# A change to a kernel

A Trainium2 kernel in raw Bass. Each change is traced through the code before it is run; then its result is given, and at the end why.

## The inputs

From the reference program:

~~~python
kernel_name = 'mk_seq_preln_d2_jaxref_r8_b31a83'
~~~

The reference program's inputs, by name, type and shape:

~~~text
L0_attn_x: float32 [16, 256, 128]
L0_attn_Wqkv: float32 [128, 384]
L0_attn_bqkv: float32 [384]
L0_attn_Wout: float32 [128, 128]
L0_attn_bout: float32 [128]
L0_ffn_wf: float32 [128, 128]
L0_ffn_uf: float32 [128, 128]
L0_ffn_bf: float32 [128]
L0_ffn_wi: float32 [128, 128]
L0_ffn_ui: float32 [128, 128]
L0_ffn_bi: float32 [128]
L0_ffn_wc: float32 [128, 128]
L0_ffn_uc: float32 [128, 128]
L0_ffn_bc: float32 [128]
L0_ffn_wo: float32 [128, 128]
L0_ffn_uo: float32 [128, 128]
L0_ffn_bo: float32 [128]
L0_ffn_in_c: float32 [128]
L1_attn_w_qkv: float32 [384, 128]
L1_attn_w_out: float32 [128, 128]
L1_ffn_Wr: float32 [128, 16]
L1_ffn_br: float32 [16]
L1_ffn_W1: float32 [16, 128, 256]
L1_ffn_b1: float32 [16, 256]
L1_ffn_W2: float32 [16, 256, 128]
L1_ffn_b2: float32 [16, 128]
~~~

## The kernel

This version passes the check below. Parts that the changes do not touch are left out, as marked.

~~~python
from contextlib import ExitStack
import concourse.bass as bass
from concourse import mybir
F32 = mybir.dt.float32
BF16 = mybir.dt.bfloat16
I32 = mybir.dt.int32
U32 = mybir.dt.uint32
ALU = mybir.AluOpType
ACT = mybir.ActivationFunctionType
AX = mybir.AxisListType
P = 128
B = 16
S = 256
D = 128
H = 16
HD = D // H
TT = S // P
EPS = 1e-5
NG = 4
RING = 3
PARTS = 3
PAIRS = PARTS * PARTS * HD
# ... lines 23 to 30 stand in the diff
class Signal:
    def __init__(self, nc, ctx, name, per=1):
        self.sem = ctx.enter_context(nc.semaphore(name))
        self.per = per
    def at(self, b, part=None):
        value = b * self.per + (self.per if part is None else part)
        assert not isinstance(value, int) or value > 0
        return value
    def due(self, b, part=None):
        value = b * self.per + (self.per if part is None else part)
        return not isinstance(value, int) or value > 0
def steady(eng, t):
    eng.nop(nofuse=True)
def newton_steps(t, pool, root, mark, b):
    y, u, v = root[:, 0, :], root[:, 1, :], root[:, 3, :]
    j = 0
    for _ in range(NEWTON):
# ... lines 48 to 53 left out
        steady(pool, t)
# ... lines 55 to 58 left out
def constants(pool, t, w):
# ... lines 60 to 79 left out
    for step, (op, base, sign) in enumerate(((ALU.is_ge, 0, 1), (ALU.is_ge, HD - 1, -1))):
        m = w["kv_mask"][:, 0:D].rearrange("p (h d) -> p h d", d=HD)
        pool.affine_select(out=m, in_=m, compare_op=op, fill=0.0, base=base, pattern=[[-HD * sign, H], [0, HD]],
                           channel_multiplier=sign).then_inc(t["consts"].sem, 1)
        pool.affine_select(out=w["kv_mask"][:, D:D + H], in_=w["kv_mask"][:, D:D + H], compare_op=op, fill=0.0, base=base,
                           pattern=[[-HD * sign, H]], channel_multiplier=sign).then_inc(t["consts"].sem, 1)
        pool.wait_ge(t["consts"].sem, 5 + 2 * step)
def attention_and_recurrence(nc, ctx, t, out_dbg=None):
    def sb(name, shape, dt=F32):
        return ctx.enter_context(nc.sbuf_tensor(name, shape, dt))
    def sig(name, per=1):
        return Signal(nc, ctx, name, per)
    with ExitStack() as scope:
        def psum(name, cols=512):
            return scope.enter_context(nc.psum_tensor(name, [P, cols], F32))
        def tmp(name, shape, dt=F32):
            return scope.enter_context(nc.sbuf_tensor(name, shape, dt))
        X, XN2T, state = t["X"], t["XN2T"], t["state"]
        ident, ident16 = t["ident"], t["ident16"]
        Wqkv, Wout = tmp("Wqkv", [P, 3 * D]), tmp("Wout", [P, D])
        Wqk = tmp("Wqk", [P, 2, D])
        bqk, bqk_s = tmp("bqk", [P, 2]), tmp("bqk_s", [P, 2])
# ... lines 102 to 105 left out
        stats1, mv1 = [tmp(f"stats1_{r}", [P, TT, 6]) for r in range(RING)], [tmp(f"mv1_{r}", [P, TT, 2]) for r in range(RING)]
        stats2, mv2 = [tmp(f"stats2_{r}", [P, TT, 6]) for r in range(RING)], [tmp(f"mv2_{r}", [P, TT, 2]) for r in range(RING)]
        root1, root2 = [tmp(f"root1_{r}", [P, 5, TT]) for r in range(RING)], [tmp(f"root2_{r}", [P, 5, TT]) for r in range(RING)]
        xn1 = [tmp(f"xn1_{r}", [P, TT, D]) for r in range(RING)]
        xn1T = [tmp(f"xn1T_{r}", [P, S]) for r in range(RING)]
        qk = [tmp(f"qk_{r}", [P, 2, S]) for r in range(RING)]
        part = tmp("part", [P, 2, PARTS, S], BF16)
        rest = tmp("rest", [P, 2, S])
        QS = [tmp(f"QS_{r}", [P, H, S], BF16) for r in range(RING)]
        KS = [tmp(f"KS_{r}", [P, H, S], BF16) for r in range(RING)]
        V = [tmp(f"V_{r}", [P, TT, H, 32]) for r in range(RING)]
        negmax = tmp("negmax", [P, TT, H])
# ... lines 118 to 124 stand in the diff
        onT = tmp("onT", [P, S])
        xb = [tmp(f"xb_{r}", [P, TT, D]) for r in range(RING)]
        xn2 = [tmp(f"xn2_{r}", [P, TT, D]) for r in range(RING)]
# ... lines 128 to 130 left out
        p_exp = [psum(f"p_exp{i}", 1024) for i in range(2)]
        p_max = [psum(f"p_max{i}") for i in range(2)]
        p_out = psum("p_out")
        p_misc = psum("p_misc")
        scratch = [nc.dram_tensor(f"scratch_{r}", [2, PARTS, HD, H * S], BF16).ap() for r in range(RING)]
        x_in = [sig(f"x_in{i}") for i in range(3)]
        w_in = sig("w_in", 16 * (8 + HD))
        consts = t["consts"]
        turned = sig("turned", 2)
        setup_done, ones_set = sig("setup_done", 5), sig("ones_set", 2)
        stats_a = sig("stats_a", 4)
        seed_a = sig("seed_a", 3)
        newton_a = sig("newton_a", 4 * NEWTON)
        norm_a = sig("norm_a", 2)
        xnT_p = sig("xnT_p")
        xnT_s = sig("xnT_s")
        qk_p = sig("qk_p")
        qk_s = sig("qk_s", 4)
        v_p = sig("v_p")
        v_s = sig("v_s")
        split = sig("split", 3)
        parts_out = sig("parts_out", 16)
        stack_in = sig("stack_in", 16 * (1 + PARTS))
        max_p = sig("max_p", 16)
        max_s = sig("max_s", 16)
        msplit = sig("msplit", 5)
        maxT_p = sig("maxT_p")
# ... lines 158 to 161 left out
        pv_p = sig("pv_p", 8)
# ... lines 163 to 181 left out
        gc_s = sig("gc_s")
# ... lines 183 to 195 left out
        def active(n, lag):
            return not isinstance(n, int) or 0 <= n - lag < B
        def at(n, first):
            return isinstance(n, int) and n == first
        block = scope.enter_context(nc.Block())
        @block.sync
        def _(sp):
# ... lines 203 to 210 stand in the diff
            sp.dma_start(Wout[:, :], t["Wout"]).then_inc(w_in.sem, 16)
            sp.dma_start(gates_w[:, :, :], t["gates_w"]).then_inc(w_in.sem, 16)
            sp.dma_start(gates_u[:, :, :], t["gates_u"]).then_inc(w_in.sem, 16)
            sp.dma_start(gates_b[:, :], t["gates_b"]).then_inc(w_in.sem, 16)
            sp.dma_start(c_start[:, :], t["in_c"]).then_inc(w_in.sem, 16)
            sp.dma_start(X[:, 4:2 * B, :], xv[:, 4:2 * B, :]).then_inc(x_in[2].sem, 16)
            def iteration(n, r):
                for step in range(5):
                    for dst, src in t["w2_loads"][2 * step:2 * step + 2] if at(n, step + 1) else []:
# ... lines 220 to 227 stand in the diff
                        .then_inc(parts_out.sem, 16)
                if active(n, 1):
                    b, q = n - 1, (r - 1) % RING
                    sp.wait_ge(maxT_s.sem, maxT_s.at(b))
                    sp.wait_ge(stack_in.sem, stack_in.at(b))
                    for i in range(PARTS):
                        sp.dma_start(QS[q][PADDED + i:PADDED + i + 1, :, :], maxT[i * H:(i + 1) * H, :])\
                            .then_inc(maxrow_in.sem, 16)
                if active(n, -1):
                    b, q = n + 1, (r + 1) % RING
                    sp.wait_ge(parts_out.sem, parts_out.at(b))
                    if isinstance(n, int) and b < RING:
                        sp.wait_ge(ones_set.sem, ones_set.at(b))
                    if score_p.due(b - RING):
                        sp.wait_ge(score_p.sem, score_p.at(b - RING))
                    keys = scratch[q][1].rearrange("k (d o) c -> (k d) o c", o=1)
                    sp.dma_start(KS[q][0:PAIRS, :, :], keys.broadcast_to([ROWS_IN, PARTS, H * S])).then_inc(stack_in.sem, 16)
                    for k in range(PARTS):
                        sp.dma_start(QS[q][k * ROWS_IN:(k + 1) * ROWS_IN, :, :], scratch[q][0].rearrange("m d c -> d m c")).then_inc(stack_in.sem, 16)
                steady(sp, t)
            pipeline(sp, iteration)
        @block.gpsimd
        def _(pool):
            constants(pool, t, t["w2"])
            def setup():
                pool.wait_ge(w_in.sem, w_in.at(0))
                pool.tensor_scalar(bqk_s[:, :], bqk[:, :], SCALE, None, ALU.mult).then_inc(setup_done.sem, 1)
                pool.memset(zeros[:, :], 0.0).then_inc(setup_done.sem, 1)
                pool.tensor_scalar(gates_uh[:, :, :], gates_u[:, :, :], 0.5, None, ALU.mult).then_inc(setup_done.sem, 1)
                pool.tensor_scalar(gates_bh[:, :], gates_b[:, :], 0.5, None, ALU.mult).then_inc(setup_done.sem, 1)
                pool.wait_ge(setup_done.sem, 4)
                pool.tensor_scalar(state[:, :], zeros[:, :], c_start[:, 0:1], 2.0, ALU.add, ALU.mult)\
                    .then_inc(setup_done.sem, 1)
            def layer_norm(b, mv, root, dst, nw, nm):
                wide = lambda m: m.rearrange("p (i o) -> p i o", o=1).broadcast_to([P, TT, D])
                pool.wait_ge(nw.sem, nw.at(b))
                steady(pool, t)
                pool.tensor_tensor(dst[:, :, :], X[:, bass.ds(2 * b, 2), :], wide(mv[:, :, 0]), ALU.subtract).then_inc(nm.sem, 1)
                pool.wait_ge(nm.sem, nm.at(b, 1))
# ... lines 267 to 280 stand in the diff
                    pool.wait_ge(qk_s.sem, qk_s.at(b))
                    if parts_out.due(b - 1):
                        pool.wait_ge(parts_out.sem, parts_out.at(b - 1))
                    pool.tensor_tensor(rest[:, :, :], qk[q][:, :, :], part[:, :, 0, :], ALU.subtract).then_inc(split.sem, 1)
                    pool.wait_ge(split.sem, split.at(b, 1))
                    steady(pool, t)
# ... lines 287 to 292 stand in the diff
                        pool.wait_ge(x1_s.sem, x1_s.at(b - RING))
                    steady(pool, t)
# ... lines 295 to 297 left out
                if active(n, 3):
                    b, q = n - 3, (r - 3) % RING
                    pool.wait_ge(seed_b.sem, seed_b.at(b))
                    newton(root2[q], newton_b, b)
                    if xn2T_p.due(b - RING):
                        pool.wait_ge(xn2T_p.sem, xn2T_p.at(b - RING))
                    layer_norm(b, mv2[q], root2[q], xn2[q], newton_b, norm_b)
            pipeline(pool, iteration)
        @block.vector
        def _(dve):
            for r in range(RING):
                dve.memset(V[r][:, :, :, :], 0.0).then_inc(t["v_set"].sem, 1)
            dve.wait_ge(t["v_set"].sem, 3)
            for r in range(RING):
                dve.memset(V[r][:, :, :, HD:HD + 1], 1.0).then_inc(t["v_set"].sem, 1)
            dve.wait_ge(t["v_set"].sem, 6)
            def layer_stats(b, stats, mv, root, st, sd, prev_norm):
                steady(dve, t)
# ... lines 316 to 319 left out
                for i in range(TT):
                    dve.wait_ge(st.sem, st.at(b, 1 + i))
                    steady(dve, t)
# ... lines 323 to 331 left out
            def row_max(b, u):
                i, hp = u // 8, u % 8
                dve.wait_ge(max_p.sem, max_p.at(b, u + 1))
                if u == 0:
                    if msplit.due(b - 1):
                        dve.wait_ge(msplit.sem, msplit.at(b - 1))
                dve.tensor_reduce(negmax[:, i, 2 * hp:2 * hp + 2], p_max[u % 2][:, :].rearrange("p (h k) -> p h k", h=2),
                                  AX.X, ALU.max, negate=True).then_inc(max_s.sem, 1)
            def split_max(b):
# ... lines 341 to 346 left out
                dve.tensor_tensor(maxrest[:, :, :], negmax[:, :, :], hs[0], ALU.subtract).then_inc(msplit.sem, 1)
# ... lines 348 to 350 left out
                dve.tensor_tensor(hs[2], maxrest[:, :, :], hs[1], ALU.subtract).then_inc(msplit.sem, 2)
            def step_cell(b):
# ... lines 353 to 357 left out
                dve.wait_ge(gc_s.sem, gc_s.at(b))
# ... lines 359 to 363 left out
            def quotient(b, i):
# ... lines 365 to 367 left out
                heads = p_misc[:, :].rearrange("p (h c) -> p h c", c=32)
                dve.reciprocal(rz[:, i, :], heads[:, :, HD]).then_inc(rz_s.sem, 1)
                dve.wait_ge(rz_s.sem, rz_s.at(b, i + 1))
                dve.tensor_tensor(on[:, i, :].rearrange("p (h d) -> p h d", d=HD), heads[:, :, 0:HD],
                                  rz[:, i, :].rearrange("p (h o) -> p h o", o=1).broadcast_to([P, H, HD]), ALU.mult)\
                    .then_inc(on_s.sem, 1)
            def iteration(n, r):
# ... lines 375 to 408 stand in the diff
                        dve.wait_ge(x1_s.sem, x1_s.at(b))
                        layer_stats(b, stats2[q], mv2[q], root2[q], stats_b, seed_b, norm_b)
                    if s == 3 and active(n, 3):
                        quotient(n - 3, 1)
                    if s == 0 and active(n, 5):
                        step_cell(n - 5)
# ... lines 415 to 423 stand in the diff
                               ACT.Copy).then_inc(turned.sem, 1)
            def iteration(n, r):
                for s in range(8):
                    if s == 0 and active(n, -1):
                        b, q = n + 1, (r + 1) % RING
                        act.wait_ge(xnT_p.sem, xnT_p.at(b))
                        if v_p.due(b - RING):
                            act.wait_ge(v_p.sem, v_p.at(b - RING))
                        act.activation(xn1T[q][:, :], p_misc[:, 0:S], ACT.Copy).then_inc(xnT_s.sem, 1)
                    if s == 1 and active(n, -1):
                        b, q = n + 1, (r + 1) % RING
                        act.wait_ge(qk_p.sem, qk_p.at(b))
                        if parts_out.due(b - 1):
                            act.wait_ge(parts_out.sem, parts_out.at(b - 1))
                        if split.due(b - 1):
                            act.wait_ge(split.sem, split.at(b - 1))
                        if at(b, 0):
                            act.wait_ge(setup_done.sem, 1)
                        for j, sc in enumerate((SCALE, 1.0)):
                            for dst in (qk[q][:, j, :], part[:, j, 0, :]):
                                act.activation(dst, p_misc[:, j * S:(j + 1) * S], ACT.Identity,
                                               bias=(bqk_s if j == 0 else bqk)[:, j:j + 1], scale=sc).then_inc(qk_s.sem, 1)
                    if s == 4 and active(n, 3):
                        b = n - 3
                        act.wait_ge(onT_p.sem, onT_p.at(b))
                        if proj_p.due(b - 1):
                            act.wait_ge(proj_p.sem, proj_p.at(b - 1))
                        act.activation(onT[:, :], p_misc[:, 0:S], ACT.Copy).then_inc(onT_s.sem, 1)
                    if s == 5 and active(n, 4):
# ... lines 453 to 456 left out
                        act.activation(xn2T[:, :], p_misc[:, 0:S], ACT.Copy).then_inc(xn2T_s.sem, 1)
                        act.activation(XN2T[:, b, :], p_misc[:, 0:S], ACT.Copy).then_inc(xn2T_k.sem, 1)
                    if s == 6 and active(n, 1):
# ... lines 460 to 463 left out
                        act.activation(maxT[:, :], p_misc[0:PARTS * H, 0:S // 2].bitcast(BF16), ACT.Copy).then_inc(maxT_s.sem, 1)
                    if s == 7 and active(n, 4):
# ... lines 466 to 469 left out
                        for j in range(2):
                            act.activation(gate[:, j, :], p_misc[:, j * S:(j + 1) * S], ACT.Tanh, bias=gates_bh[:, j:j + 1], scale=0.5)\
                                .then_inc(gfi_s.sem, 1)
                    if active(n, 2):
# ... lines 474 to 482 stand in the diff
                    if s == 0 and active(n, 3):
                        copy_out(n - 3, r, 3)
                    if s == 7 and active(n, 4):
                        b = n - 4
                        act.wait_ge(gc_p.sem, gc_p.at(b))
                        act.activation(gate[:, 2, :], p_misc[:, 0:S], ACT.Tanh, bias=gates_b[:, 2:3]).then_inc(gc_s.sem, 1)
            def copy_out(b, q, g):
                act.wait_ge(pv_p.sem, pv_p.at(b, 2 * g + 2))
# ... lines 491 to 493 left out
                act.activation(OT[q][:, g, :], p_out[:, 0:S], ACT.Copy).then_inc(OT_s.sem, 1)
            pipeline(act, iteration)
        @block.tensor
        def _(pe):
            def scores(b, q, s):
                g, kt = s // 2, s % 2
                if prob_s.due(b, s - 1):
                    pe.wait_ge(prob_s.sem, prob_s.at(b, s - 1))
                for j in range(4):
                    h = 4 * g + j
                    mm = pe.matmul(p_exp[s % 2][:, j * S:(j + 1) * S], KS[q][:, h, kt * P:(kt + 1) * P], QS[q][:, h, :],
                                   start=True, stop=True)
                mm.then_inc(score_p.sem, 1)
            def weigh(b, q, s):
                g, kt = s // 2, s % 2
                if prob_s.due(b, s + 1):
                    pe.wait_ge(prob_s.sem, prob_s.at(b, s + 1))
                if s == 0:
                    pe.wait_ge(v_s.sem, v_s.at(b))
                if kt == 0:
# ... lines 514 to 520 stand in the diff
                i, hp = u // 8, u % 8
                if max_s.due(b, u - 1):
                    pe.wait_ge(max_s.sem, max_s.at(b, u - 1))
                for j in range(2):
                    h = 2 * hp + j
                    mm = pe.matmul(p_max[u % 2][:, j * S:(j + 1) * S], QS[q][0:PADDED, h, i * P:(i + 1) * P], KS[q][0:PADDED, h, :],
                                   start=True, stop=True)
                mm.then_inc(max_p.sem, 1)
            def turn(src, n_tiles=TT):
                for i in range(n_tiles):
                    mm = pe.transpose(p_misc[:, i * P:(i + 1) * P], src[:, i, :], ident[:, :])
                return mm
            def misc(n, r, at_slot):
                b3, b4, q3, q4 = n - 3, n - 4, (r - 3) % RING, (r - 4) % RING
                if at_slot == "0" and active(n, -1):
                    c, qc = n + 1, (r + 1) % RING
                    pe.wait_ge(norm_a.sem, norm_a.at(c))
                    if active(n, 5):
# ... lines 539 to 546 stand in the diff
                if at_slot == "1" and active(n, -1):
                    c, qc = n + 1, (r + 1) % RING
                    pe.wait_ge(xnT_s.sem, xnT_s.at(c))
                    if at(c, 0):
                        pe.wait_ge(turned.sem, turned.at(0))
                    for j in range(2):
# ... lines 553 to 564 stand in the diff
                    if i:
# ... lines 566 to 573 stand in the diff
                    for g in range(NG):
                        mm = pe.transpose(p_misc[:, g * P:(g + 1) * P], OT[q3][:, g, i * P:(i + 1) * P], ident[:, :])
                    mm.then_inc(OQ_p.sem, 1)
# ... lines 577 to 579 left out
                if at_slot == "4b" and active(n, 3):
                    pe.wait_ge(onT_s.sem, onT_s.at(b3))
                    for i in range(TT):
                        mm = pe.matmul(p_misc[:, i * P:(i + 1) * P], onT[:, i * P:(i + 1) * P], Wout[:, :], start=True, stop=True)
                    mm.then_inc(proj_p.sem, 1)
                if at_slot == "5" and active(n, 4):
# ... lines 586 to 588 left out
                    else:
                        if gc_s.due(n - 5):
                            pe.wait_ge(gc_s.sem, gc_s.at(n - 5))
                    turn(xn2[q4]).then_inc(xn2T_p.sem, 1)
                if at_slot == "6" and active(n, 1):
                    if msplit.due(n - 1):
                        pe.wait_ge(msplit.sem, msplit.at(n - 1))
                    if active(n, 4):
                        pe.wait_ge(xn2T_s.sem, xn2T_s.at(b4))
                        pe.wait_ge(xn2T_k.sem, xn2T_k.at(b4))
# ... lines 599 to 605 stand in the diff
                                          maxpart[:, i, :, :].rearrange("p k h -> p (k h)"), ident16[:, :])
                    mm.then_inc(maxT_p.sem, 1)
                if at_slot == "6b" and active(n, 4):
# ... lines 609 to 614 left out
                    for j in range(2):
                        pe.matmul(p_misc[:, j * S:(j + 1) * S], gates_w[:, j, :], xn2T[:, :], start=True, stop=False)
                        mm = pe.matmul(p_misc[:, j * S:(j + 1) * S], gates_uh[:, j, :], state[:, :], start=False, stop=True)
                    mm.then_inc(gfi_p.sem, 1)
                if at_slot == "7b" and active(n, 4):
                    pe.wait_ge(gfi_s.sem, gfi_s.at(b4))
                    pe.matmul(p_misc[:, 0:S], gates_w[:, 2, :], xn2T[:, :], start=True, stop=False)
                    pe.matmul(p_misc[:, 0:S], gates_uh[:, 2, :], state[:, :], start=False, stop=True).then_inc(gc_p.sem, 1)
            def iteration(n, r):
                q1, q2 = (r - 1) % RING, (r - 2) % RING
                if at(n, -1):
                    pe.wait_ge(w_in.sem, w_in.at(0))
                    pe.wait_ge(consts.sem, t["n_consts"])
                if at(n, 1):
# ... lines 629 to 641 stand in the diff
                            if maxrow_in.due(n - 2):
                                pe.wait_ge(maxrow_in.sem, maxrow_in.at(n - 2))
                        scores(n - 2, q2, s)
# ... lines 645 to 654 stand in the diff
HID = 256
TOP = 2
TOKENS = B * S
# ... lines 658 to 667 left out
def linear_attention_and_routing(nc, ctx, t):
    def sig(name, per=1):
        return Signal(nc, ctx, name, per)
    with ExitStack() as scope:
        def psum(name, cols=512):
            return scope.enter_context(nc.psum_tensor(name, [P, cols], F32))
        def tmp(name, shape, dt=F32):
            return scope.enter_context(nc.sbuf_tensor(name, shape, dt))
# ... lines 676 to 681 left out
        KVones = [tmp(f"KVones_{r}", [P, TT, D + H]) for r in range(PAIR)]
# ... lines 683 to 692 left out
        KVm = tmp("KVm", [P, D + H])
        qfT = tmp("qfT", [P, S])
        den, on3, on3T = tmp("den", [P, TT, H]), tmp("on3", [P, TT, D]), tmp("on3T", [P, S])
# ... lines 696 to 731 left out
        def active(n, lag):
            return not isinstance(n, int) or 0 <= n - lag < B
        def at(n, first):
            return isinstance(n, int) and n == first
# ... lines 736 to 743 left out
        def plan_tiles(dve):
# ... lines 745 to 754 left out
            then(dve.tensor_tensor(full[:, :], count[:, :], w["region"][:, :], ALU.subtract))
# ... lines 756 to 766 left out
            then(dve.tensor_tensor(prevt[:, :], w["iota_t"][:, 0:1], prevt[:, :], ALU.subtract))
# ... lines 768 to 789 left out
        def _(sp):
# ... lines 791 to 793 left out
            for dst, src in t["w3_loads"]:
                sp.dma_start(dst[tuple(slice(None) for _ in dst.shape)], src).then_inc(w["loaded3"].sem, 16)
# ... lines 796 to 802 left out
        def _(pool):
# ... lines 804 to 810 left out
            for r in range(PAIR):
                pool.memset(KVones[r][:, :, D:D + H], 1.0).then_inc(s2.sem, 1)
# ... lines 813 to 818 left out
            pool.tensor_tensor(brest[:, :], w["b_all"][:, :], bparts[:, 0, :], ALU.subtract).then_inc(bsplit.sem, 1)
# ... lines 820 to 822 left out
            pool.tensor_tensor(brest[:, :], brest[:, :], bparts[:, 1, :], ALU.subtract).then_inc(bsplit.sem, 1)
            pool.wait_ge(bsplit.sem, bsplit.at(0, 5))
            pool.tensor_copy(bparts[:, 2, :], brest[:, :]).then_inc(bsplit.sem, 1)
            def iteration(n, r):
                o = 1 - r
                if active(n, 5):
# ... lines 829 to 836 left out
                    steady(pool, t)
# ... lines 838 to 841 left out
                if active(n, 4) and not (isinstance(n, int) and n - 4 < PAIR):
                    b = n - 4
                    pool.wait_ge(sent.sem, sent.at(b - PAIR))
                    steady(pool, t)
                    pool.tensor_scalar(pay[r][:, :, :, D + 1].bitcast(I32), pay[r][:, :, :, D + 1].bitcast(I32), float(PAIR * TOP * TT), None, ALU.add)\
                        .then_inc(ids_up.sem, 1)
                if active(n, 4):
                    b = n - 4
                    pool.wait_ge(nm4.sem, nm4.at(b))
                    steady(pool, t)
# ... lines 852 to 861 left out
        def _(dve):
            def root_step(m, r, step):
# ... lines 864 to 866 left out
                newton = step - 3
# ... lines 868 to 877 left out
                elif step == 1:
                    dve.wait_ge(sd.sem, sd.at(m, 1))
                    dve.tensor_scalar(u.bitcast(U32), v.bitcast(U32), 1, None, ALU.logical_shift_right).then_inc(sd.sem, 1)
                elif step == 2:
                    dve.wait_ge(sd.sem, sd.at(m, 2))
                    dve.tensor_scalar(y.bitcast(I32), u.bitcast(I32), -1.0, float(MAGIC), ALU.mult, ALU.add).then_inc(sd.sem, 1)
                elif newton < 3 * NEWTON:
                    if newton:
                        dve.wait_ge(nw.sem, nw.at(m, newton))
                    else:
                        dve.wait_ge(sd.sem, sd.at(m))
                    if newton % 3 == 0:
                        dve.tensor_tensor(u, y, y, ALU.mult).then_inc(nw.sem, 1)
                    elif newton % 3 == 1:
# ... lines 892 to 899 left out
            def iteration(n, r):
# ... lines 901 to 946 left out
                if active(n, 0):
                    dve.wait_ge(x2_s.sem, x2_s.at(n))
                    steady(dve, t)
                    for i in range(TT):
                        dve.bn_stats(stats3[r][:, i, :], X[:, 2 * n + i, :]).then_inc(st3.sem, 1)
                if active(n, 3):
                    b = n - 3
                    dve.wait_ge(x3_s.sem, x3_s.at(b))
                    steady(dve, t)
                    for i in range(TT):
                        dve.bn_stats(stats4[o][:, i, :], X[:, 2 * b + i, :]).then_inc(st4.sem, 1)
                if active(n, 0):
# ... lines 959 to 961 left out
                    steady(dve, t)
                    for i in range(TT):
                        dve.bn_aggr(mv[r][:, i, :], stats3[r][:, i, :]).then_inc(st3.sem, 1)
                if active(n, 3):
# ... lines 966 to 969 left out
                    steady(dve, t)
# ... lines 971 to 991 left out
                if active(n, 1):
                    qkp = p_qkv[:, :].rearrange("p (i c) -> p i c", i=TT)[:, :, 0:2 * D]
                    halves = [x.rearrange("p i (g a d) -> p i g a d", a=2, d=HD // 2) for x in (qkp, t2[:, :, :], w["sinf"][:, :, :])]
# ... lines 995 to 1011 left out
                if active(n, 2):
# ... lines 1013 to 1016 left out
                    dve.tensor_tensor(KVm[:, :], p_kvo[:, 0:D + H], w["kv_mask"][:, :], ALU.mult).then_inc(kv_s.sem, 1)
# ... lines 1018 to 1048 left out
                if active(n, 2):
# ... lines 1050 to 1053 left out
                    dve.tensor_scalar(den[:, :, :], outs[:, :, D:D + H], 1e-6, None, ALU.max).then_inc(o_s.sem, 1)
# ... lines 1055 to 1072 left out
                if active(n, 2):
                    b = n - 2
                    dve.wait_ge(o_s.sem, o_s.at(b, 2))
                    dve.tensor_tensor(on3[:, :, :].rearrange("p i (h d) -> p i h d", d=HD), outs[:, :, 0:D].rearrange("p i (h d) -> p i h d", d=HD),
                                      wide(den[:, :, :].rearrange("p i (h o) -> p i h o", o=1), [P, TT, H, HD]), ALU.mult).then_inc(o_s.sem, 1)
# ... lines 1078 to 1095 left out
        def _(act):
            act.wait_ge(uc_ready.sem, 1)
            act.activation(UC[:, :], p_u[:, 0:S], ACT.Identity, bias=w["bo"][:, 0:1]).then_inc(uc_ready.sem, 1)
            def iteration(n, r):
                o = 1 - r
                if active(n, 1):
# ... lines 1102 to 1106 left out
                    for i in range(TT):
                        act.activation(xn3[o][:, i, :], X[:, 2 * b + i, :], ACT.Identity, bias=root[o][:, 2, i:i + 1],
                                       scale=root[o][:, 0, i:i + 1]).then_inc(nm3.sem, 1)
# ... lines 1110 to 1126 left out
                if active(n, 2):
# ... lines 1128 to 1131 left out
                    act.activation(ex[:, :, :], rot[r][:, :, :], ACT.Exp).then_inc(el_s.sem, 1)
                    act.activation(rl[:, :, :], rot[r][:, :, :], ACT.Relu).then_inc(el_s.sem, 1)
                if active(n, 4):
# ... lines 1135 to 1140 left out
                    for i in range(TT):
                        act.activation(pay[r][:, :, i, 0:D], X[:, bass.ds(2 * b + i, 1), :].broadcast_to([P, TOP, D]), ACT.Identity,
                                       bias=root[o][:, 2, TT + i:TT + i + 1], scale=root[o][:, 0, TT + i:TT + i + 1]).then_inc(nm4.sem, 1)
# ... lines 1144 to 1175 left out
        def _(pe):
# ... lines 1177 to 1183 left out
            def turn(dst, src):
                for i in range(TT):
                    mm = pe.transpose(dst[:, i * P:(i + 1) * P], src[:, i, 0:P], ident[:, :])
                return mm
            def iteration(n, r):
# ... lines 1189 to 1205 left out
                if active(n, 3):
# ... lines 1207 to 1210 left out
                    for i in range(TT):
                        mm = pe.matmul(p_u[:, i * P:(i + 1) * P], on3T[:, i * P:(i + 1) * P], w["Wout2"][:, :], start=True, stop=True)
                    mm.then_inc(u_p.sem, 1)
# ... lines 1214 to 1231 left out
                if active(n, 4):
# ... lines 1233 to 1236 left out
                    for i in range(TT):
                        pe.matmul(p_r[:, i * E:(i + 1) * E], xn4T[:, i * P:(i + 1) * P], w["Wr"][:, :], start=True, stop=False)
                        mm = pe.matmul(p_r[:, i * E:(i + 1) * E], w["one_row"][:, :], w["br"][:, :], start=False, stop=True)
                    mm.then_inc(lg_p.sem, 1)
                if active(n, 2):
# ... lines 1242 to 1246 left out
                    for i in range(TT):
                        mm = pe.matmul(p_kvo[:, 0:D + H], feat[r][:, i, D:2 * D], KVones[r][:, i, :], start=(i == 0), stop=(i == 1))
                    mm.then_inc(kv_p.sem, 1)
# ... lines 1250 to 1257 left out
                if active(n, 2):
# ... lines 1259 to 1261 left out
                    for i in range(TT):
                        mm = pe.matmul(p_kvo[:, i * S:i * S + D + H], qfT[:, i * P:(i + 1) * P], KVm[:, :], start=True, stop=True)
                    mm.then_inc(o_p.sem, 1)
# ... lines 1265 to 1281 left out
def experts(nc, ctx, t):
    def sig(name, per=1):
        return Signal(nc, ctx, name, per)
    with ExitStack() as scope:
        def psum(name, cols=512):
            return scope.enter_context(nc.psum_tensor(name, [P, cols], F32))
        def tmp(name, shape, dt=F32):
            return scope.enter_context(nc.sbuf_tensor(name, shape, dt))
        w, X, ident, disp, back = t["w2"], t["X"], t["ident"], t["disp"], t["back"]
# ... lines 1291 to 1416 left out
        def _(pe):
# ... lines 1418 to 1420 left out
            def step(i, k, r):
                if i is not None:
# ... lines 1423 to 1425 left out
                    for h in range(2):
                        mm = pe.transpose(p_x[r % 2][:, h * P:(h + 1) * P], rows[r][:, h, 0:D], ident[:, :])
                    mm.then_inc(x_p.sem, 1)
                for j, q, _ in behind(i, k, r, 1):
# ... lines 1430 to 1434 left out
                    for h in range(2):
                        for c in range(2):
                            dst = p_hid[q % 2][:, (2 * h + c) * P:(2 * h + c + 1) * P]
                            pe.matmul(dst, w["bp"][:, bass.ds(es[h], 1), c * P:(c + 1) * P].rearrange("p o c -> p (o c)"), w["ones16"][:, :],
                                      start=True, stop=False)
                            mm = pe.matmul(dst, w1[q][:, h, c * P:(c + 1) * P], xT[q][:, h * P:(h + 1) * P], start=False, stop=True)
                    mm.then_inc(hid_p.sem, 1)
                for j, q, _ in behind(i, k, r, 2):
# ... lines 1443 to 1446 left out
                    for h in range(2):
                        dst = p_y[q % 2][:, h * D:(h + 1) * D]
# ... lines 1449 to 1453 left out
                    mm.then_inc(y_p.sem, 1)
            pipeline(pe, step)
def program(nc, x, Wqkv, bqk, bv, Wout, bout, gates_w, gates_u, gates_b, in_c, wo, uo, bo, Wqkv2, Wout2, Wr, br, W1, W2, b2, cosf, sinf, out):
    with ExitStack() as ctx:
# ... lines 1458 to 1463 left out
        t["disp"] = nc.dram_tensor("disp", [E * REGION + P, ROW], F32).ap()
        t["back"] = nc.dram_tensor("back", [TOP * TOKENS, D], F32).ap()
# ... lines 1466 to 1469 left out
                           before=sb("before", [P, P], BF16), ones16=sb("ones16", [P, P], BF16), iota_e=sb("iota_e", [P, E]),
# ... lines 1471 to 1480 left out
        w.update(W1=sb("W1", [P, E, HID + 2]), W2=sb("W2", [P, E, 2, D]), bp=sb("bp", [P, E, HID + D], BF16), b_all=sb("b_all", [E, HID + D]),
                 fill=sb("fill", [P, ROW]))
# ... lines 1483 to 1524 left out
~~~

## The check

Each version is built for the chip and then run in the instruction-level simulator with its race detector on. The run must end, and the outputs must be finite and agree with the reference within bounds. A version can fail by a data race, a semaphore race, a deadlock, NaN or inf, wrong values, a read of memory that it has not written, or a refusal by the build. The simulator fills memory that was never written with NaN and refuses most reads of bytes that still belong to an earlier tile.

## Change 1, to the kernel above

~~~diff
--- before.py
+++ after.py
@@ -23,8 +23,7 @@
 ROWS_IN = PARTS * HD
 PADDED = 96
 SCALE = HD ** -0.5
-MAX_BEFORE = range(3)
-MAX_AT = [range(a, b) for a, b in ((3, 5), (5, 7), (7, 9), (9, 11), (11, 14), (14, 16), (16, 16), (16, 16))]
+MAX_AT = [range(2 * ((s + 4) % 8), 2 * ((s + 4) % 8) + 2) for s in range(8)]
 MAGIC = 0x5F3759DF
 NEWTON = 3
 TWO_ONES = 1.0 + 0x3F80 / 2 ** 23
@@ -118,7 +117,7 @@
         maxrest = tmp("maxrest", [P, TT, H])
         maxpart = tmp("maxpart", [P, TT, PARTS, H], BF16)
         maxT = tmp("maxT", [PARTS * H, S], BF16)
-        probs = [tmp(f"probs_{r}", [P, 4, S]) for r in range(2)]
+        probs = [tmp(f"probs_{r}", [P, 4, S]) for r in range(4)]
         OT = [tmp(f"OT_{r}", [P, NG, S]) for r in range(RING)]
         rz = tmp("rz", [P, TT, H])
         on = tmp("on", [P, TT, D])
@@ -203,8 +202,6 @@
             xv = t["x_dram"].rearrange("(n p) d -> p n d", p=P)
             sp.dma_start(X[:, 0:2, :], xv[:, 0:2, :]).then_inc(x_in[0].sem, 16)
             sp.dma_start(Wqkv[:, :], t["Wqkv"]).then_inc(w_in.sem, 16)
-            for d in range(HD):
-                sp.dma_start(bqk[d * H:(d + 1) * H, :], t["bqk"].rearrange("(h d) j -> d h j", d=HD)[d]).then_inc(w_in.sem, 16)
             sp.dma_start(bv[:, :], t["bv"].partition_broadcast(P)).then_inc(w_in.sem, 16)
             sp.dma_start(bo[:, :], t["bout"].partition_broadcast(P)).then_inc(w_in.sem, 16)
             sp.dma_start(X[:, 2:4, :], xv[:, 2:4, :]).then_inc(x_in[1].sem, 16)
@@ -220,8 +217,6 @@
                         sp.dma_start(dst[tuple(slice(None) for _ in dst.shape)], src).then_inc(t["w2"]["loaded"].sem, 16)
                 if active(n, -1):
                     b, q = n + 1, (r + 1) % RING
-                    if stack_in.due(b - 1):
-                        sp.wait_ge(stack_in.sem, stack_in.at(b - 1))
                     sp.wait_ge(qk_s.sem, qk_s.at(b))
                     sp.wait_ge(split.sem, split.at(b))
                     sp.dma_start(scratch[q].rearrange("j i d (h t) -> (d h) (j i) t", t=S), part[:, :, :, :].rearrange("p j i t -> p (j i) t"))\
@@ -267,14 +262,7 @@
                 pool.tensor_tensor(dst[:, :, :], dst[:, :, :], wide(root[:, 0, :]), ALU.mult).then_inc(nm.sem, 1)
             newton = lambda root, mark, b: newton_steps(t, pool, root, mark, b)
             def iteration(n, r):
-                if active(n, -2):
-                    pool.wait_ge(seed_a.sem, seed_a.at(n + 2))
-                    q = (r + 2) % RING
-                    newton(root1[q], newton_a, n + 2)
-                    if xnT_p.due(n + 2 - RING):
-                        pool.wait_ge(xnT_p.sem, xnT_p.at(n + 2 - RING))
-                    layer_norm(n + 2, mv1[q], root1[q], xn1[q], newton_a, norm_a)
-                if at(n, -2):
+                if at(n, -1):
                     setup()
                 if active(n, -1):
                     b, q = n + 1, (r + 1) % RING
@@ -287,6 +275,13 @@
                     pool.tensor_copy(part[:, :, 1, :], rest[:, :, :]).then_inc(split.sem, 1)
                     pool.wait_ge(split.sem, split.at(b, 2))
                     pool.tensor_tensor(part[:, :, 2, :], rest[:, :, :], part[:, :, 1, :], ALU.subtract).then_inc(split.sem, 1)
+                if active(n, -2):
+                    pool.wait_ge(seed_a.sem, seed_a.at(n + 2))
+                    q = (r + 2) % RING
+                    newton(root1[q], newton_a, n + 2)
+                    if xnT_p.due(n + 2 - RING):
+                        pool.wait_ge(xnT_p.sem, xnT_p.at(n + 2 - RING))
+                    layer_norm(n + 2, mv1[q], root1[q], xn1[q], newton_a, norm_a)
                 if active(n, 2):
                     b, q = n - 2, (r - 2) % RING
                     if x1_s.due(b - RING):
@@ -375,34 +370,27 @@
                 for i in range(3):
                     if at(n, i - 2):
                         dve.wait_ge(x_in[i].sem, 16)
-                for q in range(RING):
-                    if at(n, q - 2):
-                        dve.memset(QS[q][64:, :, :].bitcast(F32), 0.0).then_inc(ones_set.sem, 1)
-                        dve.memset(KS[q][64:, :, :].bitcast(F32), TWO_ONES).then_inc(ones_set.sem, 1)
                 for s in range(8):
-                    units = [lambda u=u: row_max(n - 1, u) for u in MAX_AT[s]] if active(n, 1) else []
-                    if s == 7 and active(n, 0):
-                        units = [lambda u=u: row_max(n, u) for u in MAX_BEFORE]
-                    units += [lambda: None] * (3 - len(units))
+                    lag = 1 if s < 4 else 0
+                    units = [lambda u=u: row_max(n - lag, u) for u in MAX_AT[s]] if active(n, lag) else [lambda: None] * 2
                     units[0]()
                     if s == 2 and active(n, 0):
                         dve.wait_ge(v_p.sem, v_p.at(n))
                         if pv_p.due(n - RING):
                             dve.wait_ge(pv_p.sem, pv_p.at(n - RING))
-                        dve.tensor_tensor(V[r][:, :, :, 0:HD], p_misc[:, 0:S].rearrange("p (i h d) -> p i h d", i=TT, d=HD),
+                        dve.tensor_tensor(V[r][:, :, :, 0:HD], p_out[:, S:2 * S].rearrange("p (i h d) -> p i h d", i=TT, d=HD),
                                           bv[:, :].rearrange("p (o h d) -> p o h d", o=1, d=HD).broadcast_to([P, TT, H, HD]), ALU.add)\
                             .then_inc(v_s.sem, 1)
                     if s == 3 and active(n, 3):
                         quotient(n - 3, 0)
                     units[1]()
-                    units[2]()
                     if s == 4 and active(n, 3):
                         b, q = n - 3, (r - 3) % RING
                         dve.wait_ge(proj_p.sem, proj_p.at(b))
                         dve.wait_ge(xb_s.sem, xb_s.at(b))
                         dve.tensor_tensor(X[:, bass.ds(2 * b, 2), :], p_misc[:, 0:S].rearrange("p (i d) -> p i d", i=TT), xb[q][:, :, :], ALU.add)\
                             .then_inc(x1_s.sem, 1)
-                    if s == 5 and active(n, 1):
+                    if s == 3 and active(n, 1):
                         split_max(n - 1)
                     if s == 5 and active(n, 3):
                         b, q = n - 3, (r - 3) % RING
@@ -415,9 +403,15 @@
                     if s == 1 and active(n, -2):
                         q = (r + 2) % RING
                         layer_stats(n + 2, stats1[q], mv1[q], root1[q], stats_a, seed_a, norm_a)
+                    for q in range(RING):
+                        if s == 1 and at(n, q - 2):
+                            dve.memset(QS[q][64:, :, :].bitcast(F32), 0.0).then_inc(ones_set.sem, 1)
+                            dve.memset(KS[q][64:, :, :].bitcast(F32), TWO_ONES).then_inc(ones_set.sem, 1)
             pipeline(dve, iteration)
         @block.scalar
         def _(act):
+            for d in range(HD):
+                act.dma_start(bqk[d * H:(d + 1) * H, :], t["bqk"].rearrange("(h d) j -> d h j", d=HD)[d]).then_inc(w_in.sem, 16)
             act.wait_ge(w_in.sem, w_in.at(0))
             for j in range(2):
                 act.activation(Wqk[:, j, :].rearrange("p (d h) -> p d h", h=H), Wqkv[:, j * D:(j + 1) * D].rearrange("p (h d) -> p d h", d=HD),
@@ -474,9 +468,9 @@
                         b = n - 2
                         if score_p.due(b, s + 1):
                             act.wait_ge(score_p.sem, score_p.at(b, s + 1))
-                        if pv_p.due(b, s - 1):
-                            act.wait_ge(pv_p.sem, pv_p.at(b, s - 1))
-                        act.activation(probs[s % 2][:, :, :].rearrange("p j q -> p (j q)"), p_exp[s % 2][:, :], ACT.Exp)\
+                        if pv_p.due(b, s - 3):
+                            act.wait_ge(pv_p.sem, pv_p.at(b, s - 3))
+                        act.activation(probs[s % 4][:, :, :].rearrange("p j q -> p (j q)"), p_exp[s % 2][:, :], ACT.Exp)\
                             .then_inc(prob_s.sem, 1)
                         if s % 2 == 0 and s > 0:
                             copy_out(n - 2, (r - 2) % RING, s // 2 - 1)
@@ -514,7 +508,7 @@
                     if OT_s.due(b, g):
                         pe.wait_ge(OT_s.sem, OT_s.at(b, g))
                 for j in range(4):
-                    mm = pe.matmul(p_out[32 * j:32 * j + 32, 0:S], V[q][:, kt, 4 * g + j, :], probs[s % 2][:, j, :],
+                    mm = pe.matmul(p_out[32 * j:32 * j + 32, 0:S], V[q][:, kt, 4 * g + j, :], probs[s % 4][:, j, :],
                                    start=(kt == 0), stop=(kt == 1))
                 mm.then_inc(pv_p.sem, 1)
             def maxima(b, q, u):
@@ -539,8 +533,6 @@
                         pe.wait_ge(gc_s.sem, gc_s.at(n - 5))
                     elif active(n, 2):
                         pe.wait_ge(maxT_s.sem, maxT_s.at(n - 2))
-                    elif active(n, 1):
-                        pe.wait_ge(v_s.sem, v_s.at(n - 1))
                     elif active(n, 0):
                         pe.wait_ge(qk_s.sem, qk_s.at(n))
                     turn(xn1[qc]).then_inc(xnT_p.sem, 1)
@@ -553,12 +545,10 @@
                         mm = pe.matmul(p_misc[:, j * S:(j + 1) * S], Wqk[:, j, :], xn1T[qc][:, :], start=True, stop=True)
                     mm.then_inc(qk_p.sem, 1)
                 if at_slot == "2" and active(n, 0):
-                    if active(n, -1):
-                        pe.wait_ge(qk_s.sem, qk_s.at(n + 1))
-                    else:
-                        pe.wait_ge(gc_s.sem, gc_s.at(n - 5))
-                    for i in range(TT):
-                        mm = pe.matmul(p_misc[:, i * P:(i + 1) * P], xn1T[r][:, i * P:(i + 1) * P], Wqkv[:, 2 * D:3 * D], start=True, stop=True)
+                    if v_s.due(n - 1):
+                        pe.wait_ge(v_s.sem, v_s.at(n - 1))
+                    for i in range(TT):
+                        mm = pe.matmul(p_out[:, S + i * P:S + (i + 1) * P], xn1T[r][:, i * P:(i + 1) * P], Wqkv[:, 2 * D:3 * D], start=True, stop=True)
                     mm.then_inc(v_p.sem, 1)
                 if at_slot in ("3", "3b") and active(n, 3):
                     i = ("3", "3b").index(at_slot)
@@ -566,8 +556,8 @@
                         pe.wait_ge(on_s.sem, on_s.at(b3, 1))
                     else:
                         pe.wait_ge(OT_s.sem, OT_s.at(b3))
-                        if active(n, 0):
-                            pe.wait_ge(v_s.sem, v_s.at(n))
+                        if active(n, -1):
+                            pe.wait_ge(qk_s.sem, qk_s.at(n + 1))
                         elif active(n, 5):
                             if gc_s.due(n - 5):
                                 pe.wait_ge(gc_s.sem, gc_s.at(n - 5))
@@ -599,7 +589,7 @@
                     elif active(n, 3):
                         pe.wait_ge(x1_s.sem, x1_s.at(b3))
                     else:
-                        pe.wait_ge(v_s.sem, v_s.at(n))
+                        pe.wait_ge(qk_s.sem, qk_s.at(n + 1))
                     steady(pe, t)
                     for i in range(TT):
                         mm = pe.transpose(p_misc[0:PARTS * H, i * P // 2:(i + 1) * P // 2].bitcast(BF16),
@@ -629,13 +619,12 @@
                     pe.wait_ge(setup_done.sem, 5)
                     pe.wait_ge(t["v_set"].sem, 6)
                 for s in range(8):
-                    units = [lambda u=u: maxima(n - 1, q1, u) for u in MAX_AT[s]] if active(n, 1) else []
-                    if s == 7 and active(n, 0):
+                    lag, qm = (1, q1) if s < 4 else (0, r)
+                    units = [lambda u=u: maxima(n - lag, qm, u) for u in MAX_AT[s]] if active(n, lag) else [lambda: None] * 2
+                    if s == 4 and active(n, 0):
                         pe.wait_ge(stack_in.sem, stack_in.at(n))
                         if isinstance(n, int) and n < RING:
                             pe.wait_ge(ones_set.sem, ones_set.at(n))
-                        units = [lambda u=u: maxima(n, r, u) for u in MAX_BEFORE]
-                    units += [lambda: None] * (3 - len(units))
                     units[0]()
                     if active(n, 2):
                         if s == 0:
@@ -645,10 +634,11 @@
                     misc(n, r, str(s))
                     units[1]()
                     if s == 0 and active(n, 3):
-                        weigh(n - 3, r, 7)
-                    if s and active(n, 2):
-                        weigh(n - 2, q2, s - 1)
-                    units[2]()
+                        for back in (6, 7):
+                            weigh(n - 3, r, back)
+                    if s and s % 2 == 0 and active(n, 2):
+                        for back in (s - 2, s - 1):
+                            weigh(n - 2, q2, back)
                     misc(n, r, str(s) + "b")
             pipeline(pe, iteration)
 E = 16
~~~

### Trace

1. Hunks in order.
 - `MAX_AT` becomes two units per slot: s=4..7 give u=0..7, s=0..3 give u=8..15; `MAX_BEFORE` goes.
 - `probs` goes from two to four buffers, +2 × 4 KiB per partition.
 - The sixteen `bqk` DMAs leave the SP queue (later hunk: ACT queue).
 - SP loses `sp.wait_ge(stack_in.sem, stack_in.at(b - 1))`.
 - Pool: `setup()` moves from n=-2 to n=-1; the layer norm of n+2 moves after the split.
 - DVE: V is read from `p_out[:, S:2 * S]`; row maxima use lag 0 or 1; `split_max` moves to s==3; the QS/KS memsets move to s==1.
 - ACT: `probs[s % 4]`, waiting `pv_p.at(b, s - 3)`.
 - PE: `weigh` reads `probs[s % 4]`; the V matmul writes p_out and waits only for `v_s.at(n - 1)`; p_misc waits are rewritten; `weigh` runs in pairs at even s.

2. Maxima. For n=1, s=4..7 run units 0..7 of batch 1, after s=0..3 ran units 8..15 of batch 0. PE and DVE use the same table and lags, so order agrees. Unit 0 overwrites negmax after `msplit.at(b - 1)`, which `split_max` at s==3 raises just before. `QS[r]` is ready by `stack_in.at(n)` and `ones_set.at(n)`. Consistent.

3. Probs. ACT at slot s writes buffer s%4, last read by weigh s-4; `pv_p.at(b, s - 3)` counts s-3 finished weighs, the last being number s-4. For s=0 the value is 8b-3: weigh 4 of batch b-1. That closes reuse. At PE s=2 weighs 0 and 1 need probabilities 0 and 1, whose scores ran at s=0 and 1. No cycle appears. The SBUF total cannot be formed from the printed lines.

4. `bqk` on ACT. w_in still receives 8 SP increments and 16 ACT increments of 16, and 16*(8+8)=384 is the only target. ACT issues its DMAs before waiting. 8 SP transfers (Wqkv, bv, bo, Wout, two gate weights, gates_b, c_start) match the constant.

5. Pool. `setup()` at n=-1 precedes the split that needs `qk_s.at(0)`, and ACT's `setup_done` wait for b=0 falls in n=-1 also. Batch 0's norm runs at n=-2, so PE at n=-1 finds `norm_a.at(0)`. This order has no loop.

6. Removed stack_in wait: do scratch reads stay protected? scratch for b=n+1 overwrites what b-3=n-2 read; SP in iteration n-1 waited `stack_in.at(n-2)`. Yes for n≥2, the first reuse.

7. Does the semaphore still separate batches? For n≥1 SP waits `maxT_s.at(n-1)`; that comes from PE slot 6 of iteration n, behind PE's s=4 wait for `stack_in.at(n)`. Batch n is therefore landed before batch n+1 loads start. At n=0 there is no maxT wait. SP waits qk_s.at(1), split.at(1), parts_out.at(1), ones_set.at(1); PE slot 1 and ACT slot 1 of iteration 0 precede PE's s=4, and no printed line among them waits for stack_in. So batch 1's loads are issued with no wait for batch 0's `stack_in` count, and PE's wait for 64 can count increments of both. The Trainium skill's DMA page warns of exactly this for two DMAs in flight sharing a semaphore. A possible fault at start-up, dependent on whether batch 0's loads have finished.

8. p_misc without V. Slot 0 at n=1 now falls to `qk_s.at(1)`, the last user of p_misc being the qk product of iteration 0. Slot 3 waits `qk_s.at(n + 1)`, again the preceding user; at n=15 it waits `gc_s.at(10)`. Slot 6 for n=1,2 waits `qk_s.at(n + 1)`. These close.

9. p_out. It is 512 fp32 columns: 2 KiB, one bank. Columns 0:S hold the weighted sums, S:2S now hold V. Does the V matmul's `start=True` wipe an open group? Weighs come as kt=0 then kt=1 inside one PE block, and slot 2 precedes that block, so no group is open. PE starts and finishes matmuls in order, so the sums stay right.

10. Who else is in that bank while PE writes? Middle trip, n=5, s=2 on PE: scores, V(5) matmul into S:2S, `units[1]`, then `weigh(3, ..., 0)` and `weigh(3, ..., 1)` into 0:S, all four quadrants. DVE at s=2 waits `v_p.at(5)` and then reads `p_out[:, S:2 * S]`. PE's following waits are max_s for unit 13 (value 12: row maxima 0..11, while DVE's V add comes after unit 12), prob_s up to 2, `v_s.at(3)` for batch n-2, and OT_s of the previous group. None waits for `v_s.at(5)`. So DVE's read and PE's weigh write of the same bank and quadrants are unordered.

11. A second pair: ACT's `copy_out(n - 3, r, 3)` reads `p_out[:, 0:S]` at its s=0, after pv_p of weigh 7 and after exponential 0. PE's V matmul at s=2 waits `v_s.at(n - 1)`; its scores at s=2 wait only for exponential 0, which ACT issues before that copy. `OT_s.at(b3)` is waited for in slot 3, too late. Thus the V write can meet ACT's read of the bank.

12. Does address disjointness excuse this? The Trainium skill's PSUM page says two engines in one bank and quadrant at once collide even at disjoint columns, and that guards go by bank × quadrant. The old code kept V in p_misc, whose users wait for each other, so this exposure is new. The p_exp (two banks each), p_max, p_out and p_misc buffers fill all eight banks, so p_out shares nothing else.

13. Weighing. The bank conflict in steps 10 and 11 recurs in every steady iteration, with PE's weigh directly behind the V matmul that releases DVE; it is the strongest fault. The n=0 stack_in window comes earlier in time, yet hinges on load timing and how increments from one queue are judged. Values would be finite and right if accesses were judged by bytes alone, which leaves some chance of a pass. The forecast is a PSUM bank race on p_out, with the semaphore race as runner-up.

Verdict before the run: it fails with a data race (chance of passing: 24 in 100).

### Result

The version failed with a semaphore race.

~~~text
SemaphoreRace: SP (I-79) increments semaphore 129:stack_in from 64 to 80 and is not ordered after PE (I-4320)'s wait for it >= 64, which can be met by SP (I-69) (incremented it to 16), SP (I-70) (incremented it to 32), SP (I-71) (incremented it to 48), SP (I-72) (incremented it to 64) and also by SP (I-70) (incremented it to 32), SP (I-71) (incremented it to 48), SP (I-72) (incremented it to 64) and this update: on hardware the wait may pass after either.
~~~

## Trying a fix

Step 7 found this: SP (I-79), raising 64 to 80, is batch 1's first load; PE (I-4320) is the wait `stack_in.at(0)`. The deleted wait had ordered them. SP needs it before the loads only, so the scratch write stays early; SP's own `stack_in.at(b)` wait is covered too.

~~~diff
--- before.py
+++ after.py
@@ -232,4 +232,6 @@
                     b, q = n + 1, (r + 1) % RING
                     sp.wait_ge(parts_out.sem, parts_out.at(b))
+                    if stack_in.due(b - 1):
+                        sp.wait_ge(stack_in.sem, stack_in.at(b - 1))
                     if isinstance(n, int) and b < RING:
                         sp.wait_ge(ones_set.sem, ones_set.at(b))
~~~

Every load of batch b now follows the 64 * b increments of the earlier batches, so no wait for a batch can count a later one's. The wait needs only DMAs already issued, so it adds no cycle, and no count or space changes. The remaining risk is the shared `p_out` bank of steps 10 and 11: the columns are disjoint, but a check that goes by bank would fail there. A pass is somewhat likelier than that. Chance of passing: 66 in 100.

The patched version failed with a data race.

~~~text
PsumBankConflict: PSUM bank conflict (core 0): DVE READ(p_out) and the earlier PE WRITE(p_out) both use PSUM bank 6, partitions 0-31, and nothing orders them: the earlier instruction is PE instruction #97 and engine DVE is only synchronized with PE instructions through #94. Two engines may not access one 2048-byte PSUM bank within the same 32-partition quadrant at the same time, reads included and whether or not their bytes overlap (here partitions 0-31 on PE and 0-127 on DVE): the bank is one single-ported RAM per partition and the hardware does not arbitrate. On trn2 the NEFF runs to completion and NRT reports TRAINIUM_NC_ERROR_TYPE_PSUM_COLLISION (NRT_EXEC_COMPLETED_WITH_ERR, code 1004), a colliding read can return corrupted data and a colliding Activation or DVE write is mostly dropped; measured for every pairing of a PE write, an Activation read or write and a DVE read or write in one block, clean across quadrants and across banks. Order the two with a semaphore wait, or put them on different banks. (neuron-cc's scheduler fences such pairs, in a pass concourse does not run; Tile
~~~

### A second try, on top of the first

The semaphore race is gone; the fault it hid now shows, the one of steps 10 and 11. Counting PE's instructions up to n=2, #93 and #94 are the V matmuls and #97 opens `weigh(0, q2, 0)`. DVE's V read waits only for `v_p`, hence through #94, while the weigh waits for no `v_s` of batch n. Moving V into `p_out[:, S:2 * S]` set this off, though bytes stay disjoint. The weighs need `v_s.at(n)` first. Step 11's pair needs `OT_s.at(b3)` before the V matmul, which otherwise meets `copy_out(n - 3, r, 3)`. Together they also order ACT's and DVE's reads: DVE follows `v_p` and so that copy, and `copy_out(n - 2, ..., 0)` follows the weighs. All eight banks are taken, so two waits are the cure that keeps V out of `p_misc`.

~~~diff
--- before.py
+++ after.py
@@ -548,4 +548,6 @@
                     mm.then_inc(qk_p.sem, 1)
                 if at_slot == "2" and active(n, 0):
+                    if active(n, 3):
+                        pe.wait_ge(OT_s.sem, OT_s.at(b3))
                     if v_s.due(n - 1):
                         pe.wait_ge(v_s.sem, v_s.at(n - 1))
@@ -639,4 +641,6 @@
                         for back in (6, 7):
                             weigh(n - 3, r, back)
+                    if s == 2 and active(n, 0):
+                        pe.wait_ge(v_s.sem, v_s.at(n))
                     if s and s % 2 == 0 and active(n, 2):
                         for back in (s - 2, s - 1):
~~~

Every use of `p_out` is then chained: last copy, V matmul, V read, weighs, first copy. No cycle shows: ACT makes that copy at s=0 from weigh 7, which PE issued at s=0, and DVE's V add needs `v_p`, `pv_p` and maxima that PE issued before. Later weighs already wait for `OT_s`. Left-out waits, such as those in `copy_out`, or one more fault behind this one remain possible, but a pass is likely. Chance of passing: 77 in 100.

The patched version passed the check.

The patched version passed in the simulator; it was not run on a chip. The two patches together cure both faults. The second message bears out step 10's pair; the `OT_s` wait for step 11's pair was never run alone. PE now holds its later work for DVE's V add, even at n=0 and n=1, where no weigh follows. The older `v_s.at(n - 1)` wait is left redundant. The second forecast allowed for left-out lines.

## Why change 1 failed

An increment that a wait does not count is safe if ordered after the wait, or after the increments that it counted. The deleted wait gave the second order. The Trainium skill's DMA page tells of trn2 waits met early by two DMAs sharing a semaphore; that harm was not run.

The second fault goes by bank × quadrant, whatever the columns, as the second message states. Before the change V stood in `p_misc`, whose users wait for each other.

The trace in hindsight. Step 7 found the pair and the missing order, but called it "A possible fault at start-up, dependent on whether batch 0's loads have finished". Step 13 ranked it below p_out because it "hinges on load timing". The race needs no unlucky timing: step 7's own list of SP waits leaves batch 1's loads ordered after neither PE's wait nor batch 0's increments.

For the same reason step 2's "`QS[r]` is ready by `stack_in.at(n)`" does not hold for the detector at n=0: the wait there can be met by two different sets of increments.

Steps 1 and 4 miscount. HD is 128 // 16 = 8, so there are eight `bqk` DMAs, not sixteen, and ACT adds eight increments of 16. The target is 16 * (8 + 8) = 256, not 384.

Step 10 was right about the bank, and the run after the first patch confirmed it. The conflict begins at n=2, the first trip with a weigh behind the V matmul, so it comes after the start-up race and was hidden by it. Step 11's pair follows from the printed waits; no message reported it. The patched version orders both.

To carry over. When a wait is removed from a DMA queue whose transfers share one counting semaphore, look in every iteration, the first ones included, for another wait that holds the next batch's increments until the earlier batch's increments have been waited for, or until the consumer's wait has passed. If there is none, and a wait can be met by two different sets of increments, treat the race as certain, not timing-dependent. When a product moves into another PSUM bank, order it against every other engine's access to that bank in the same 32-partition quadrants, whatever the columns.
